# A change to a kernel

A Trainium2 kernel in Tile for eight cores. Each change is traced through the code before it is run; then its result is given, and at the end why.

## The inputs

From the reference program:

~~~python
kernel_name = 'mk_adaln_d1_jaxref_r4_85f897'
~~~

The reference program's inputs, by name, type and shape, before any split over the cores:

~~~text
L0_attn_x: bfloat16 [1, 2048, 1024]
L0_attn_Wq: bfloat16 [1024, 1024]
L0_attn_Wk: bfloat16 [1024, 256]
L0_attn_Wv: bfloat16 [1024, 256]
L0_attn_Wo: bfloat16 [1024, 1024]
L0_ffn_route_w: bfloat16 [8, 1024]
L0_ffn_A: bfloat16 [8, 16, 1024]
L0_ffn_Bw: bfloat16 [8, 1024, 16]
L0_c: bfloat16 [1, 1024]
L0_wmod: bfloat16 [1024, 6144]
~~~

## The kernel

This version passes the check below.

~~~python
from contextlib import ExitStack
import numpy as np
import concourse.bass as bass
from concourse import mybir
F32 = mybir.dt.float32
BF = mybir.dt.bfloat16
FP16 = mybir.dt.float16
U32 = mybir.dt.uint32
ACT = mybir.ActivationFunctionType
ALU = mybir.AluOpType
AX = mybir.AxisListType
ET = mybir.EngineType
PSUM = bass.MemoryType.PSUM
GROUPS = [list(range(8))]
MESH = ("core_a", "core_b", "hbm")
SCALE = 1.0 / float(np.sqrt(32.0))
STAND = 3.3 / (0.7978845608 * 32.0)
NC = 8
CT = 256
TK = 32
def input_shard_spec():
    return {
        "L0_attn_Wq": (None, MESH),
        "L0_attn_Wk": (None, MESH),
        "L0_attn_Wv": (None, MESH),
    }
def _tables():
    import ml_dtypes
    bf = ml_dtypes.bfloat16
    inv = (1.0 / 500000.0 ** (np.arange(0, 32, 2, dtype=np.float32) / 32)).astype(np.float32)
    fr = np.outer(np.arange(2048, dtype=np.float32), inv).astype(np.float32)
    c, s = np.cos(fr), np.sin(fr)
    cc = np.concatenate([c, c], 1).reshape(16, 128, 32).transpose(1, 0, 2)
    ss = np.concatenate([s, s], 1).reshape(16, 128, 32).transpose(1, 0, 2)
    rope = np.stack([cc, ss], 2).reshape(128, 16 * 2 * 32).astype(np.float16)
    eye = np.eye(128, dtype=np.float32)
    i = np.arange(128)
    pm = 0.25 * np.concatenate([i[:, None] // 4 == i[None, :] // 4, i[:, None] % 32 == i[None, :] % 32], 1)
    pm = np.ascontiguousarray(pm).astype(np.float32)
    cmask = np.where(i[None, :] <= i[:, None], 0.0, -3e38).astype(np.float32)
    iota = np.tile(np.arange(8, dtype=np.float32), (128, 1))
    f32c = np.ascontiguousarray(np.concatenate([eye, cmask, iota], 1)).astype(np.float32)
    km = np.where(i[None, :] < i[:, None], -1e30, 0.0)
    bfc = np.concatenate([km, eye], 1).astype(bf)
    return dict(rope=rope, pm=pm, f32c=f32c, bfc=bfc, eyeh=eye.astype(np.float16))
def kernel(tc, ins, outs):
    nc = tc.nc
    tb = {k: nc.inline_tensor(v, name="k_" + k) for k, v in _tables().items()}
    with ExitStack() as st:
        _body(tc, nc, ins, outs[0], tb, st)
def _after(tc, inst, dep):
    tc.add_manual_dep(inst.ins, dep.ins.name, mybir.DependencyInfo(
        mybir.DependencyClass.Sync, mybir.DependencyReason.DATA), reason="order")
def _body(tc, nc, ins, out, tb, st):
    x = ins["L0_attn_x"]
    cst = st.enter_context(tc.sbuf_pool(name="cst", bufs=1))
    big = st.enter_context(tc.sbuf_pool(name="big", bufs=1))
    wk = st.enter_context(tc.sbuf_pool(name="wk", bufs=3))
    ppool = st.enter_context(tc.sbuf_pool(name="pp", bufs=6))
    ps_s = st.enter_context(tc.tile_pool(name="ps_s", bufs=2, space=PSUM))
    ps_v = st.enter_context(tc.tile_pool(name="ps_v", bufs=1, space=PSUM))
    ps_m = st.enter_context(tc.tile_pool(name="ps_m", bufs=3, space=PSUM))
    def mm(shape, dt, name):
        return ps_m.tile(shape, dt, tag="mm", name=name)
    nc.scalar.preload_act_table_set("natural_log_exp_and_others")
    pid = nc.sync.partition_id()
    cb_ = cst.tile([128, 8], BF, name="c_in")
    nc.scalar.dma_start(out=cb_[:], in_=ins["L0_c"][0, :].rearrange("(p k) -> p k", k=8))
    wm = big.tile([128, 6, 8, 128], BF, name="wm")
    wmv = ins["L0_wmod"].rearrange("(p k) (m c) -> p k m c", k=8, m=6)
    def load_wm(m):
        return nc.sync.dma_start(out=wm[:, m], in_=wmv[:, :, m, bass.ds(pid * 128, 128)])
    xo = big.tile([128, NC, 256], BF, name="xo")
    xv = x[0].rearrange("(c s) (h d) -> h s c d", c=NC, h=4)
    xa = big.tile([128, NC, 256], BF, name="xa")
    xav = x[0].rearrange("(c r t) (h f) -> r (t h) c f", c=NC, r=8, h=4)
    nc.sync.dma_start(out=xa[:, 0, :], in_=xav[bass.ds(pid, 1), :, 0, :].rearrange("o p f -> (o p) f"))
    load_wm(1)
    load_wm(0)
    pmt = cst.tile([128, 2, 128], F32, name="pmt")
    nc.scalar.dma_start(out=pmt[:].rearrange("p a b -> p (a b)"), in_=tb["pm"][:, :])
    idh = cst.tile([128, 128], FP16, name="idh")
    nc.scalar.dma_start(out=idh[:], in_=tb["eyeh"][:, :])
    wqkv = big.tile([128, 8, 192], BF, name="wqkv")
    nc.sync.dma_start(out=wqkv[:, :, 0:128], in_=ins["L0_attn_Wq"].rearrange("(k p) n -> p k n", p=128))
    nc.sync.dma_start(out=wqkv[:, :, 128:160], in_=ins["L0_attn_Wk"].rearrange("(k p) n -> p k n", p=128))
    nc.sync.dma_start(out=wqkv[:, :, 160:192], in_=ins["L0_attn_Wv"].rearrange("(k p) n -> p k n", p=128))
    nc.sync.dma_start(out=xa[:, 1:NC, :], in_=xav[bass.ds(pid, 1), :, 1:NC, :].rearrange("o p c f -> (o p) c f"))
    rope = cst.tile([128, 16, 2, 32], FP16, name="rope")
    nc.sync.dma_start(out=rope[:].rearrange("p t a d -> p (t a d)"), in_=tb["rope"][:, :])
    fc = cst.tile([128, 264], F32, name="fc")
    nc.sync.dma_start(out=fc[:], in_=tb["f32c"][:, :])
    bfc = cst.tile([128, 256], BF, name="bfc")
    nc.sync.dma_start(out=bfc[:], in_=tb["bfc"][:, :])
    eyef, cmask, iota8 = fc[:, 0:128], fc[:, 128:256], fc[:, 256:264]
    kmask, idb = bfc[:, 0:128], bfc[:, 128:256]
    wo = big.tile([128, 8, 1024], BF, name="wo")
    an = big.tile([128, 1024], BF, name="an")
    rn = big.tile([8, 1024], BF, name="rn")
    bwn = big.tile([128, 8, 8, 16], BF, name="bwn")
    def late1(dep):
        for m in (2, 4, 3, 5):
            _after(tc, load_wm(m), dep)
        _after(tc, nc.sync.dma_start(out=an[:], in_=ins["L0_ffn_A"].rearrange("e r d -> (e r) d")), dep)
        _after(tc, nc.sync.dma_start(out=rn[:], in_=ins["L0_ffn_route_w"][:, :]), dep)
    def late2(dep):
        for h in range(4):
            _after(tc, nc.sync.dma_start(out=xo[32 * h:32 * h + 32, :, :], in_=xv[h, bass.ds(pid * TK, TK), :, :]), dep)
        wov = ins["L0_attn_Wo"].rearrange("(k p) n -> p k n", p=128)
        for k in range(0, 8, 2):
            _after(tc, nc.sync.dma_start(out=wo[:, k:k + 2], in_=wov[:, k:k + 2]), dep)
        _after(tc, nc.sync.dma_start(out=bwn[:], in_=ins["L0_ffn_Bw"].rearrange("e (j p) r -> p e j r", p=128)), dep)
    q4s = [big.tile([128, 2, 4, 64], FP16, name=f"q4_{c}") for c in range(NC)]
    k4s = [big.tile([128, 2, 2, 64], FP16, name=f"k4_{c}") for c in range(NC)]
    V = big.tile([128, 16, 33], BF, name="V")
    ones = cst.tile([128, 128], F32, name="ones")
    onesh = cst.tile([1, 128], FP16, name="onesh")
    half = cst.tile([128, 2], F32, name="half")
    Lst = cst.tile([128, NC, 8], F32, name="Lst")
    nc.gpsimd.memset(half[:, 0:1], -0.5)
    nc.gpsimd.memset(half[:, 1:2], 0.5)
    nc.gpsimd.memset(onesh[:], 1.0)
    nc.gpsimd.memset(V[:, :, 32:33], 1.0)
    nc.gpsimd.memset(ones[:], 1.0)
    def init_qk(c):
        nc.gpsimd.memset(q4s[c][:, :, :, 32:64], 0.0)
        nc.gpsimd.memset(k4s[c][:, :, :, 32:33], 1.0)
        nc.gpsimd.memset(k4s[c][:, :, :, 33:64], 0.0)
    kT2 = big.tile([128, 2, 2048], FP16, name="kT2")
    nc.vector.memset(kT2[64:128, 0, :], 0.0)
    nc.vector.memset(kT2[0:64, 1, :], 0.0)
    for c in range(2):
        init_qk(c)
    scs = cst.tile([128, 8, 3], BF, name="scs")
    def silu_c():
        cf = cst.tile([128, 8], F32, name="cf")
        nc.vector.tensor_copy(cf[:], cb_[:])
        ce = cst.tile([128, 8], F32, name="ce")
        nc.scalar.activation(ce[:], cf[:], ACT.Exp, scale=-1.0)
        nc.vector.tensor_scalar(ce[:], ce[:], 1.0, None, op0=ALU.add)
        nc.vector.reciprocal(ce[:], ce[:])
        nc.vector.tensor_tensor(cf[:], cf[:], ce[:], op=ALU.mult)
        res = cst.tile([128, 8], F32, name="res")
        nc.vector.tensor_copy(scs[:, :, 0], cf[:])
        nc.vector.tensor_tensor(res[:], cf[:], scs[:, :, 0], op=ALU.subtract)
        nc.vector.tensor_copy(scs[:, :, 1], res[:])
        nc.vector.tensor_tensor(res[:], res[:], scs[:, :, 1], op=ALU.subtract)
        nc.vector.tensor_copy(scs[:, :, 2], res[:])
    def mods(ms, tag):
        n = len(ms)
        pm = mm([128, n, 3], F32, "pm" + tag)
        for i, m in enumerate(ms):
            for k in range(8):
                nc.tensor.matmul(pm[:, i, :], lhsT=wm[:, m, k, :], rhs=scs[:, k, :],
                                 start=(k == 0), stop=(k == 7))
        mod1 = cst.tile([128, n], F32, name="mod1" + tag)
        nc.vector.tensor_reduce(mod1[:], pm[:], axis=AX.X, op=ALU.add)
        mod = cst.tile([128, 8, n], F32, name="mod" + tag)
        with tc.collective(replica_groups=GROUPS, shared_outs=[mod[:]], sems=1, stream="m" + tag) as cc:
            (recv,) = cc.sems
            inc = cc.remote_dma_broadcast_einops(mod[:], mod1[:], remote_sem=recv, repeat="R p f -> S p R f")
            cc.wait_inc(recv, inc, acquire=[mod[:]])
        return {m: mod[:, :, i] for i, m in enumerate(ms)}
    def ln_stats(srcs, tag, w):
        n = len(srcs)
        st6 = wk.tile([128, n, 6], F32, tag="st6" + tag, name="st6" + tag)
        mv = wk.tile([128, 2, n], F32, tag="mv" + tag, name="mv" + tag)
        for i, src in enumerate(srcs):
            nc.vector.bn_stats(st6[:, i, :], src)
            nc.vector.bn_aggr(mv[:, :, i], st6[:, i, :])
        return mv
    def ln_mean(mv, tag, w):
        n = mv.shape[2]
        pl = mm([128, 2, n], F32, "pl")
        nc.tensor.matmul(pl[:].rearrange("p a n -> p (a n)"), lhsT=pmt[:, w, :], rhs=mv[:].rearrange("p a n -> p (a n)"),
                         start=True, stop=True)
        ms = wk.tile([128, 2, n], F32, tag="ms" + tag, name="ms" + tag)
        nc.vector.tensor_copy(ms[:], pl[:])
        d = wk.tile([128, n], F32, tag="d" + tag, name="d" + tag)
        nc.vector.tensor_tensor(d[:], mv[:, 0, :], ms[:, 0, :], op=ALU.subtract)
        nc.vector.tensor_tensor(d[:], d[:], d[:], op=ALU.mult)
        return ms, d
    def ln_rstd(ms, d, tag, w):
        n = d.shape[1]
        pl2 = mm([128, n], F32, "pl2")
        nc.tensor.matmul(pl2[:], lhsT=pmt[:, w, :], rhs=d[:], start=True, stop=True)
        rs = wk.tile([128, n], F32, tag="rs" + tag, name="rs" + tag)
        nc.vector.scalar_tensor_tensor(rs[:], pl2[:], 1e-5, ms[:, 1, :], op0=ALU.add, op1=ALU.add)
        nc.gpsimd.tensor_tensor(rs[:], rs[:], half[:, 0:1].to_broadcast([128, n]), op=ALU.pow)
        return rs
    def xhat(src, ms, rs, i, tag):
        xh = wk.tile([128, 256], FP16, tag="xh" + tag, name="xh" + tag, bufs=4)
        nc.vector.tensor_scalar(xh[:], src, ms[:, 0, i:i + 1], rs[:, i:i + 1], op0=ALU.subtract, op1=ALU.mult)
        return xh
    def xh_transposed(xh, dst, order):
        pt = mm([128, 2, 128], FP16, "pth")
        for k in range(2):
            nc.tensor.transpose(pt[:, k, :], xh[:, k * 128:(k + 1) * 128], idh[:])
        nc.vector.tensor_copy(dst.rearrange("p (h k) t -> p k h t", h=4),
                              pt[:].rearrange("p k (%s) -> p k h t" % order, h=4))
    gathered = set()
    hTg = [big.tile([128, 8, 8, TK], FP16, name=f"hTg{c}") for c in range(NC)]
    def ln1(cs):
        t = "n%d" % len(cs)
        mv = ln_stats([xa[:, c, :] for c in cs], t, 0)
        yield 3
        ms, d = ln_mean(mv, t, 0)
        yield 2
        rs = ln_rstd(ms, d, t, 0)
        yield 2
        xhs = [xhat(xa[:, c, :], ms, rs, i, "1") for i, c in enumerate(cs)]
        yield 2
        for i, c in enumerate(cs):
            xh = xhs[i]
            hown = big.tile([128, 8, TK], FP16, name=f"hown{c}")
            xh_transposed(xh, hown[:], "t h")
            g = hTg[c]
            with tc.collective(replica_groups=GROUPS, shared_outs=[g[:]], sems=1, stream=f"h{c % 2}") as cc:
                (recv,) = cc.sems
                inc = cc.remote_dma_broadcast_einops(g[:], hown[:], remote_sem=recv, repeat="R p k t -> S p k R t")
                cc.wait_inc(recv, inc, acquire=[g[:]])
            gathered.add(c)
            yield 1
    P = {}
    def prep_post():
        M2 = mods((2, 4, 3, 5), "b")
        def gate(raw, name):
            sg = cst.tile([128, 8], F32, name=name + "_s")
            nc.vector.tensor_scalar(sg[:], raw, 0.0, 2.0, op0=ALU.is_ge, op1=ALU.mult)
            mg = cst.tile([128, 8], F32, name=name + "_m")
            nc.vector.tensor_scalar(mg[:], raw, -1.0, None, op0=ALU.mult)
            nc.vector.tensor_tensor(mg[:], mg[:], raw, op=ALU.max)
            nc.vector.tensor_scalar(mg[:], mg[:], 0.25, None, op0=ALU.max)
            nc.vector.tensor_scalar(sg[:], sg[:], -1.0, None, op0=ALU.add)
            nc.vector.tensor_tensor(mg[:], mg[:], sg[:], op=ALU.mult)
            return mg
        arr = big.tile([128, 8, 136], BF, name="arr")
        pa = mm([128, 8, 128], BF, "pa")
        for k in range(8):
            nc.tensor.transpose(pa[:, k, :], an[:, k * 128:(k + 1) * 128], idb)
        nc.vector.tensor_copy(arr[:, :, 0:128], pa[:])
        yield 1
        pr = mm([128, 8, 8], BF, "pr")
        for k in range(8):
            nc.tensor.transpose(pr[:, k, :], rn[:, k * 128:(k + 1) * 128], idb[0:8, 0:8])
        nc.vector.tensor_copy(arr[:, :, 128:136], pr[:])
        yield 2
        ga = gate(M2[2], "ga")
        gab = big.tile([128, 256], F32, name="gab")
        pg = mm([128, 256], F32, "pg")
        for h in range(4):
            dg = wk.tile([128, 2, 128], F32, tag="dg", name="dg")
            for k in range(2):
                nc.vector.tensor_scalar(dg[:, k, :], eyef, ga[:, h * 2 + k:h * 2 + k + 1], None, op0=ALU.mult)
            yield 2
            nc.tensor.matmul(pg[32 * h:32 * h + 32, :], lhsT=ones[:, 0:32], rhs=dg[:].rearrange("p a b -> p (a b)"),
                             start=True, stop=True, tile_position=(0, 32 * h), skip_group_check=True)
        nc.vector.tensor_copy(gab[:], pg[:])
        yield 1
        cb1 = cst.tile([128, 8], F32, name="cb1")
        nc.vector.tensor_scalar(cb1[:], M2[4], 1.0, None, op0=ALU.add)
        sbh = cst.tile([128, 8], FP16, name="sbh")
        nc.vector.tensor_copy(sbh[:], M2[3])
        ar = big.tile([128, 8, 144], FP16, name="ar")
        rf = wk.tile([128, 8, 8], F32, tag="rf", name="rf")
        nc.vector.tensor_tensor(rf[:], arr[:, :, 128:136], cb1[:].unsqueeze(2).to_broadcast([128, 8, 8]), op=ALU.mult)
        nc.vector.tensor_copy(ar[:, :, 128:136], rf[:])
        nc.vector.tensor_tensor(ar[:, :, 136:144], rf[:], ar[:, :, 128:136], op=ALU.subtract)
        for k in range(8):
            nc.vector.tensor_scalar(ar[:, k, 0:128], arr[:, k, 0:128], cb1[:, k:k + 1], None, op0=ALU.mult)
        yield 1
        pb_ = mm([1, 136], F32, "pbias")
        for k in range(8):
            nc.tensor.matmul(pb_[:], lhsT=sbh[:, k:k + 1], rhs=arr[:, k, :], start=(k == 0), stop=(k == 7))
        abf = cst.tile([1, 136], F32, name="abf")
        nc.vector.tensor_copy(abf[:], pb_[:])
        ab = cst.tile([1, 144], FP16, name="ab")
        nc.vector.tensor_copy(ab[:, 0:136], abf[:])
        nc.vector.tensor_tensor(ab[:, 136:144], abf[:, 128:136], ab[:, 128:136], op=ALU.subtract)
        yield 1
        gb = gate(M2[5], "gb")
        bwr = big.tile([128, 8, 8, 16], BF, name="bwr")
        for j in range(8):
            nc.vector.tensor_scalar(bwr[:, j], bwn[:, :, j, :], gb[:, j:j + 1], None, op0=ALU.mult)
        yield 2
        pb = mm([128, 8, 128], BF, "pb")
        for j in range(8):
            nc.tensor.transpose(pb[:, j, :], bwr[:, j].rearrange("p e r -> p (e r)"), idb)
        bwg = big.tile([128, 1024], BF, name="bwg")
        nc.vector.tensor_copy(bwg[:], pb[:].rearrange("p a b -> p (a b)"))
        P.update(gab=gab, ar=ar, ab=ab, bwg=bwg)
        yield 1
    qT = big.tile([128, 2, 2048], FP16, name="qT")
    wf = big.tile([128, 8, 192], FP16, name="wf")
    wb = cst.tile([1, 192], FP16, name="wb")
    kap = cst.tile([128, 1], F32, name="kap")
    def fold_wqkv(M):
        ca1 = cst.tile([128, 8], F32, name="ca1")
        nc.vector.tensor_scalar(ca1[:], M[1], 1.0, None, op0=ALU.add)
        sah = cst.tile([128, 8], FP16, name="sah")
        nc.vector.tensor_copy(sah[:], M[0])
        for k in range(8):
            nc.vector.tensor_scalar(wf[:, k, :], wqkv[:, k, :], ca1[:, k:k + 1], None, op0=ALU.mult)
        pb = mm([1, 192], F32, "pbq")
        for k in range(8):
            nc.tensor.matmul(pb[:], lhsT=sah[:, k:k + 1], rhs=wqkv[:, k, :], start=(k == 0), stop=(k == 7))
        nc.vector.tensor_copy(wb[:], pb[:])
    def stand_scale():
        sq = cst.tile([128, 8, 32], F32, name="sq")
        nc.vector.tensor_tensor(sq[:], wf[:, :, 128:160], wf[:, :, 128:160], op=ALU.mult)
        s1 = cst.tile([128, 1], F32, name="s1")
        nc.vector.tensor_reduce(s1[:], sq[:].rearrange("p a b -> p (a b)"), axis=AX.X, op=ALU.add)
        pk = mm([128, 1], F32, "pkap")
        nc.tensor.matmul(pk[:], lhsT=ones[:], rhs=s1[:], start=True, stop=True)
        nc.vector.tensor_copy(kap[:], pk[:])
        nc.gpsimd.tensor_tensor(kap[:], kap[:], half[:, 1:2], op=ALU.pow)
        nc.vector.tensor_scalar(kap[:], kap[:], -STAND, None, op0=ALU.mult)
    def exact_block0():
        q4, k4 = q4s[0], k4s[0]
        pt = mm([128, 3, 128], FP16, "pt0")
        for p in range(2):
            nc.tensor.transpose(pt[:, p, :], q4[:, 0, 2 * p:2 * p + 2, :].rearrange("p h d -> p (h d)"), idh[:])
        nc.tensor.transpose(pt[:, 2, :], k4[:, 0].rearrange("p j d -> p (j d)"), idh[:])
        qk0 = wk.tile([128, 3, 128], FP16, tag="qk0", name="qk0")
        nc.vector.tensor_copy(qk0[:], pt[:])
        yield 1
        mx = wk.tile([128, 2, 2], F32, tag="mx", name="mx")
        pdd = [mm([128, 2, 128], F32, "s00") for j in range(2)]
        for p in range(2):
            for j in range(2):
                nc.tensor.matmul(pdd[j][:, p, :], lhsT=qk0[64 * j:64 * j + 32, p, :],
                                 rhs=qk0[64 * j:64 * j + 32, 2, :], start=True, stop=True,
                                 tile_position=(64 * j, 0))
        for j in range(2):
            sm = wk.tile([128, 2, 128], F32, tag="sm", name="sm")
            nc.vector.tensor_tensor(sm[:], pdd[j][:], cmask.unsqueeze(1).to_broadcast([128, 2, 128]), op=ALU.add)
            nc.vector.tensor_reduce(mx[:, :, j], sm[:], axis=AX.X, op=ALU.max)
        nc.vector.tensor_scalar(q4[:, 0, :, 32], mx[:].rearrange("p a j -> p (a j)"), -1.0, None, op0=ALU.mult)
    first_mm = {}
    def qkv(c):
        q4, k4 = q4s[c], k4s[c]
        ps = mm([128, 2, 192], F32, "qkv")
        def rope_of(b0, n):
            bs = slice(b0, b0 + n)
            t0 = c * 2 + b0
            A = wk.tile([128, 2, 5, 32], FP16, tag="rA", name="rA")
            B = wk.tile([128, 2, 5, 32], FP16, tag="rB", name="rB")
            src = ps[:, bs, 0:160].rearrange("p b (h d) -> p b h d", d=32)
            nc.vector.tensor_tensor(A[:, bs], src, rope[:, t0:t0 + n, 0, :].unsqueeze(2).to_broadcast([128, n, 5, 32]), op=ALU.mult)
            nc.vector.tensor_tensor(B[:, bs], src, rope[:, t0:t0 + n, 1, :].unsqueeze(2).to_broadcast([128, n, 5, 32]), op=ALU.mult)
            nc.vector.tensor_tensor(q4[:, bs, :, 0:16], A[:, bs, 0:4, 0:16], B[:, bs, 0:4, 16:32], op=ALU.subtract)
            nc.vector.tensor_tensor(q4[:, bs, :, 16:32], A[:, bs, 0:4, 16:32], B[:, bs, 0:4, 0:16], op=ALU.add)
            def kb(t, lo):
                return t[:, bs, 4:5, lo:lo + 16].to_broadcast([128, n, 2, 16])
            nc.vector.tensor_tensor(k4[:, bs, :, 0:16], kb(A, 0), kb(B, 16), op=ALU.subtract)
            nc.vector.tensor_tensor(k4[:, bs, :, 16:32], kb(A, 16), kb(B, 0), op=ALU.add)
            nc.vector.tensor_copy(V[:, t0:t0 + n, 0:32], ps[:, bs, 160:192])
        def stand_of(b0, n):
            l1 = wk.tile([128, 2, 4], F32, tag="l1", name="l1")
            nc.vector.tensor_reduce(l1[:, b0:b0 + n], q4[:, b0:b0 + n, :, 0:32], axis=AX.X, op=ALU.add,
                                    apply_absolute_value=True)
            nc.vector.tensor_scalar(q4[:, b0:b0 + n, :, 32], l1[:, b0:b0 + n], kap[:, 0:1], None, op0=ALU.mult)
        for b in range(2):
            for k in range(8):
                i = nc.tensor.matmul(ps[:, b, :],
                                     lhsT=hTg[c][:, k, 4 * b:4 * b + 4, :].rearrange("p r t -> p (r t)"),
                                     rhs=wf[:, k, :], start=(k == 0), stop=False)
                if c not in first_mm:
                    first_mm[c] = i
                if k % 2 == 1 and k < 7:
                    yield 1
            nc.tensor.matmul(ps[:, b, :], lhsT=onesh[0:1, :], rhs=wb[:], start=False, stop=True)
            if c == 0:
                rope_of(b, 1)
                if b == 1:
                    stand_of(1, 1)
                    yield 2
                    yield from exact_block0()
            elif b == 1:
                rope_of(0, 2)
                stand_of(0, 2)
            yield 1
        yield 4
        pq = mm([128, 3, 256], FP16, "pq")
        for b in range(2):
            for p in range(2):
                nc.tensor.transpose(pq[:, p, b * 128:(b + 1) * 128],
                                    q4[:, b, 2 * p:2 * p + 2, :].rearrange("p h d -> p (h d)"), idh[:])
            nc.tensor.transpose(pq[:, 2, b * 128:(b + 1) * 128], k4[:, b].rearrange("p j d -> p (j d)"), idh[:])
        nc.vector.tensor_copy(kT2[0:64, 0, c * CT:(c + 1) * CT], pq[0:64, 2, :])
        nc.vector.tensor_copy(kT2[64:128, 1, c * CT:(c + 1) * CT], pq[64:128, 2, :])
        nc.vector.tensor_copy(qT[:, :, c * CT:(c + 1) * CT], pq[:, 0:2, :])
        yield 1
    ctx = {}
    cgs = {}
    def emit_S(stp):
        c, kb = stp["k"]
        off = max(0, kb - 2 * c) * 128
        s = ps_s.tile([128, 2, 2, CT], F32, tag="s", name="s")
        diag = kb >= 2 * c
        for j in range(2):
            if diag:
                nc.tensor.matmul(s[:, j, :, off:off + 128], lhsT=idb, rhs=kmask.unsqueeze(1).to_broadcast([128, 2, 128]),
                                 start=True, stop=False, skip_group_check=True)
            nc.tensor.matmul(s[:, j, :, off:], lhsT=kT2[:, j, kb * 128:(kb + 1) * 128],
                             rhs=qT[:, :, c * CT + off:(c + 1) * CT],
                             start=not diag, stop=True, skip_group_check=True)
        Pt = ppool.tile([128, 2, 2, CT], BF, tag="P", name="P")
        nc.scalar.activation(Pt[:, :, :, off:], s[:, :, :, off:], ACT.Exp, scale=SCALE)
        stp["P"] = Pt
    def emit_PV(stp):
        c, kb = stp["k"]
        if kb == 0:
            ctx[c] = ps_v.tile([128, 2, 2, 2, 33], F32, tag="pv", name="pv")
        pv = ctx[c]
        Pt = stp["P"]
        for j in range(2):
            for p in range(2):
                for b in range(max(0, kb - 2 * c), 2):
                    nc.tensor.matmul(pv[:, j, p, b, :], lhsT=Pt[:, j, p, b * 128:(b + 1) * 128], rhs=V[:, kb, :],
                                     start=(kb == 0 and j == 0 and b == 0 and p == 0), stop=(kb == 2 * c + b),
                                     skip_group_check=True)
        if kb < 2 * c + 1:
            return
        ctxn = wk.tile([128, 2, 2, 2, 32], BF, tag="ctxn", name="ctxn")
        L = Lst[:, c, :].rearrange("p (j q b) -> p j q b", j=2, q=2)
        nc.vector.tensor_copy(L, pv[:, :, :, :, 32])
        rc = wk.tile([128, 2, 2, 2], F32, tag="rc", name="rc")
        nc.vector.reciprocal(rc[:], L)
        for j in range(2):
            nc.vector.tensor_tensor(ctxn[:, :, :, j, :].rearrange("t b p d -> t p b d"), pv[:, j, :, :, 0:32],
                                    rc[:, j].unsqueeze(3).to_broadcast([128, 2, 2, 32]), op=ALU.mult)
        ctx[c] = ctxn
    def send_ctx(c):
        ctxn = ctx[c]
        pc = mm([128, CT], BF, "pc")
        for b in range(2):
            nc.tensor.transpose(pc[:, b * 128:(b + 1) * 128], ctxn[:, b].rearrange("p a b d -> p (a b d)"), idb)
        ctxT = wk.tile([128, 8, TK], BF, tag="ctxT", name="ctxT")
        nc.vector.tensor_copy(ctxT[:].rearrange("p s t -> p (s t)"), pc[:])
        cg = big.tile([128, 8, TK], BF, name=f"cg{c}")
        with tc.collective(replica_groups=GROUPS, shared_outs=[cg[:]], sems=1, stream=f"a{c % 2}") as cc:
            (recv,) = cc.sems
            inc = cc.remote_dma_broadcast_einops(cg[:], ctxT[:], remote_sem=recv, rearrange="R p S t -> S p R t")
            cc.wait_inc(recv, inc, acquire=[cg[:]])
        cgs[c] = cg
    def post(c):
        cg = cgs[c]
        gab, ar, ab, bwg = P["gab"], P["ar"], P["ab"], P["bwg"]
        w = mm([128, 256], F32, "w")
        for r in range(8):
            for n in range(4):
                nc.tensor.matmul(w[32 * n:32 * n + 32, :], lhsT=cg[:, r, :], rhs=wo[:, r, n * 256:(n + 1) * 256],
                                 start=(r == 0), stop=(r == 7), tile_position=(0, 32 * n), skip_group_check=True)
            if r == 3:
                yield 1
        x1 = wk.tile([128, 256], F32, tag="x1", name="x1")
        nc.vector.tensor_tensor(x1[:], w[:], gab[:], op=ALU.mult)
        nc.vector.tensor_tensor(x1[:], x1[:], xo[:, c, :], op=ALU.add)
        mv = ln_stats([x1[:]], "2", 1)
        yield 3
        ms, d = ln_mean(mv, "2", 1)
        yield 2
        rs = ln_rstd(ms, d, "2", 1)
        xh = xhat(x1[:], ms, rs, 0, "2")
        yield 3
        h2 = wk.tile([128, 8, TK], FP16, tag="h2", name="h2")
        xh_transposed(xh, h2[:], "h t")
        yield 2
        pr = mm([TK, 144], F32, "pr2")
        for k in range(8):
            nc.tensor.matmul(pr[:], lhsT=h2[:, k, :], rhs=ar[:, k, :], start=(k == 0), stop=False)
        nc.tensor.matmul(pr[:], lhsT=onesh[0:1, 0:TK], rhs=ab[:], start=False, stop=True)
        lg = wk.tile([TK, 16], F32, tag="lg", name="lg")
        nc.vector.tensor_copy(lg[:], pr[:, 128:144])
        nc.vector.tensor_tensor(lg[:, 0:8], lg[:, 0:8], lg[:, 8:16], op=ALU.add)
        m8 = wk.tile([TK, 8], F32, tag="m8", name="m8")
        nc.vector.max(m8[:], lg[:, 0:8])
        i8 = wk.tile([TK, 8], U32, tag="i8", name="i8")
        nc.vector.max_index(i8[:], m8[:], lg[:, 0:8])
        ix = wk.tile([TK, 1], F32, tag="ix", name="ix")
        nc.vector.tensor_copy(ix[:], i8[:, 0:1])
        rw = wk.tile([TK, 8], F32, tag="rw", name="rw")
        nc.vector.tensor_scalar(rw[:], iota8[0:TK], ix[:, 0:1], m8[:, 0:1], op0=ALU.is_equal, op1=ALU.mult)
        wh = wk.tile([TK, 8, 16], BF, tag="wh", name="wh")
        nc.vector.tensor_tensor(wh[:], pr[:, 0:128].rearrange("p (e r) -> p e r", r=16),
                                rw[:].unsqueeze(2).to_broadcast([TK, 8, 16]), op=ALU.mult)
        yield 4
        pw = mm([128, TK], BF, "pw")
        nc.tensor.transpose(pw[:], wh[:].rearrange("p e r -> p (e r)"), idb[0:TK, 0:TK])
        whT = wk.tile([128, TK], BF, tag="whT", name="whT")
        nc.vector.tensor_copy(whT[:], pw[:])
        yield 2
        po = mm([128, 256], F32, "po")
        for n in range(4):
            nc.tensor.matmul(po[32 * n:32 * n + 32, :], lhsT=whT[:], rhs=bwg[:, n * 256:(n + 1) * 256],
                             start=True, stop=True, tile_position=(0, 32 * n), skip_group_check=True)
        x2 = wk.tile([128, 256], BF, tag="x2", name="x2")
        nc.vector.tensor_tensor(x2[:], po[:], x1[:], op=ALU.add)
        og = big.tile([128, 8, 256], BF, name=f"og{c % 4}", tag=f"og{c % 4}")
        with tc.collective(replica_groups=GROUPS, shared_outs=[og[:]], sems=1, stream=f"o{c % 2}") as cc:
            (recv,) = cc.sems
            inc = cc.remote_dma_broadcast_einops(og[:], x2[:], remote_sem=recv, repeat="R p f -> S p R f")
            cc.wait_inc(recv, inc, acquire=[og[:]])
        for h in range(4):
            eng = nc.scalar if (c == NC - 1 and h % 2) else nc.sync
            eng.dma_start(out=out[0, c * CT:(c + 1) * CT, h * 256:(h + 1) * 256].rearrange("(r t) d -> t r d", t=TK),
                          in_=og[32 * h:32 * h + 32])
        yield 1
    def run(*gens):
        for g in gens:
            for _ in g:
                pass
    l0 = ln1([0])
    next(l0)
    silu_c()
    next(l0)
    next(l0)
    next(l0)
    M1 = mods((0, 1), "a")
    run(l0)
    fold_wqkv(M1)
    stand_scale()
    for c in range(2, NC):
        init_qk(c)
    junk = ps_v.tile([128, 512], F32, tag="pv", name="junk")
    for _ in range(10):
        nc.tensor.matmul(junk[:], lhsT=idh[:], rhs=wf[:, 0:2, :].rearrange("p a b -> p (a b)"), start=True, stop=True)             if False else nc.tensor.matmul(junk[:, 0:384], lhsT=idb, rhs=wqkv[:, 0:2, :].rearrange("p a b -> p (a b)"),
                                           start=True, stop=True)
    steps = [dict(k=(c, kb)) for c in range(NC) for kb in range(2 * c + 2)]
    tasks = [("l1", lambda: ln1([1, 2, 3])), ("q0", lambda: qkv(0)), ("q1", lambda: qkv(1)),
             ("l4", lambda: ln1([4, 5, 6, 7])), ("q2", lambda: qkv(2)), ("q3", lambda: qkv(3)),
             ("pp", prep_post), ("q4", lambda: qkv(4)), ("p0", lambda: post(0)), ("q5", lambda: qkv(5)),
             ("p1", lambda: post(1)), ("p2", lambda: post(2)), ("q6", lambda: qkv(6)), ("p3", lambda: post(3)),
             ("q7", lambda: qkv(7)), ("p4", lambda: post(4)), ("p5", lambda: post(5)), ("p6", lambda: post(6))]
    sent = {}
    done = set()
    active = []
    LA = 2
    pe = [0.0]
    mm0 = nc.tensor.matmul
    def startable(name, i):
        if name[0] == "q":
            return int(name[1:]) in gathered
        if name[0] == "p" and name != "pp":
            return "pp" in done and sent.get(int(name[1:]), 10 ** 6) + 4 <= i
        return True
    def cost():
        return 0
    def advance(a, i):
        try:
            a[2] = i + next(a[1])
        except StopIteration:
            active.remove(a)
            done.add(a[0])
    def fill(i, budget):
        n = 0
        while n < budget:
            k = 0
            while k < len(tasks) and len(active) < 3:
                if startable(tasks[k][0], i):
                    nm, f = tasks.pop(k)
                    active.append([nm, f(), i])
                else:
                    k += 1
                    if k > 2:
                        break
            a = next((a for a in active if a[2] <= i), None)
            if a is None:
                return
            advance(a, i)
            n += 1
    def force(name):
        if name[0] == "q" and int(name[1:]) not in gathered:
            force("l1" if int(name[1:]) < 4 else "l4")
        while name not in done:
            a = next((a for a in active if a[0] == name), None)
            if a is None:
                k = next(k for k, t in enumerate(tasks) if t[0] == name)
                nm, f = tasks.pop(k)
                a = [nm, f(), 0]
                active.append(a)
            advance(a, 0)
    for i in range(-14, 0):
        fill(i, 2)
    late1(first_mm[0])
    emitted = 0
    for i, s in enumerate(steps):
        c = s["k"][0]
        while emitted < min(len(steps), i + 1 + LA):
            force("q%d" % steps[emitted]["k"][0])
            if steps[emitted]["k"] == (3, 0):
                late2(first_mm[3])
            emit_S(steps[emitted])
            emitted += 1
        fill(i, 2)
        emit_PV(s)
        if i + 1 == len(steps) or steps[i + 1]["k"][0] != c:
            send_ctx(c)
            sent[c] = i
    while active or tasks:
        force((active[0][0] if active else tasks[0][0]))
    run(post(NC - 1))
~~~

## The check

Each version is built for the chip and then run in the instruction-level simulator with its race detector on. The run must end, and the outputs must be finite and agree with the reference within bounds. A version can fail by a data race, a semaphore race, a deadlock, NaN or inf, wrong values, a read of memory that it has not written, or a refusal by the build. The simulator fills memory that was never written with NaN and refuses most reads of bytes that still belong to an earlier tile. Tile gives a tile its slot at its first write; tiles of one tag take their slots in the order in which the code first writes them, while other ready work may be reordered; a deadlock over slots is found when the kernel is built.

## Change 1, to the kernel above

~~~diff
--- before.py
+++ after.py
@@ -511,6 +511,7 @@
         for g in gens:
             for _ in g:
                 pass
+    st.enter_context(tc.manual_schedule(engines={ET.PE, ET.Activation, ET.DVE, ET.Pool, ET.SP}))
     l0 = ln1([0])
     next(l0)
     silu_c()
~~~

### Trace

1. One hunk, one line: before `l0 = ln1([0])` it enters `tc.manual_schedule(engines={ET.PE, ET.Activation, ET.DVE, ET.Pool, ET.SP})` on the exit stack, so it covers everything traced afterwards. No buffer, bank, tag, shape or index changes. The name and its argument say that these five engines keep the order in which the code writes their instructions; the builder's source is not printed.

2. What this removes: until now ready work on one engine could pass blocked work. With fixed queues, an instruction waiting for a slot holds up everything written after it on its engine. Data edges and `_after` edges all point from earlier code to later code, so they cannot close a cycle. Slot waits can: a new tile's first write may need a reader that stands later in the code.

3. Question: do the simple pools close? `ps_s` has 2 slots, and `emit_S` writes the matmuls and the exp that reads them together. `ps_v` has 1 slot, and `pv` for chunk c+1 begins after chunk c's reads. `ppool` has 6 slots and LA=2 keeps about 3 alive. `junk` has no reader. These close.

4. Tags shared between interleaved generators remain: `xh1` (`bufs=4`) and `mm` (3 banks). The order comes from `fill(i, 2)` for i = -14..-1. At i=-14 the tasks are l1, q0, q1, l4. l1 starts; q0 starts (0 is in `gathered` after `run(l0)`); q1 is not startable, so k=1; l4 returns True and starts. Active: l1, q0, l4.

5. Advances by hand, two at most per i:
   - -14: l1 stats (next -11), q0 first matmuls.
   - -13: q0, l4 stats (next -10).
   - -12: q0.
   - -11: l1 `ln_mean` (next -9), q0 finishes b=0.
   - -10: q0, l4 `ln_mean` (next -8).
   - -9: l1 `ln_rstd` (next -7), q0.
   - -8: q0, l4 `ln_rstd` (next -6).
   - -7: l1 writes three `xh1` tiles (next -5); q0 finishes b=1, rope and stand, `yield 2`.
   - -6: l4 writes four `xh1` tiles.
   - -5: l1 transposes c=1 and copies; q0 `exact_block0` writes `pt0` and copies `qk0`.
   - -4: l1 transposes c=2 and copies; q0 writes `pdd`.
   - -3: l1 transposes c=3.

6. `xh1` slots: t0 is l0's tile, t1..t3 are l1's, t4..t7 are l4's. At i=-6 t1..t3 are live and their only readers, the PE transposes, stand later in the code. t4 takes t0's slot; t5 waits for t1, t6 for t2, t7 for t3.

7. Is that already a cycle? Not yet, because PE is another queue. The c=1 transposes need only t1, written at -7, and an `mm` bank. q0's `ps` was read by DVE at -7, so the banks are free. They run and t5 proceeds. Then `pt0` takes a second bank: its q4/k4 inputs were written by DVE at -7 or earlier. The c=2 transposes take the third bank; t2 is released and t6 proceeds.

8. t7 waits for the c=3 transposes. Before them on PE stand the `pdd` matmuls, which read `qk0`. Its copy `nc.vector.tensor_copy(qk0[:], pt[:])` is written at -5, behind t7 on DVE. So DVE waits at t7 for PE, and PE waits at `pdd` for DVE. The Trainium skill states that the VectorE queue is strict FIFO and that TensorE matmuls stay in program order, so the hardware offers no way past.

9. Does it depend on `pdd` alone? No. All three `mm` banks (c=1, `pt0`, c=2) await DVE copies written after t7. The c=3 transposes could get no bank even without `pdd`. Both routes lead to the same cycle.

10. Correction to the scope of step 2: the unmodified version escapes because those copies may pass the blocked t7 on DVE; tag order only fixes first writes within one tag. The added line takes exactly that freedom away.

11. Later places: x1 allows 3 concurrent posts against `bufs=3`, which closes; three generators each holding an `mm` tile would add another risk, but the cycle at i=-4 comes first. Nothing alters values or operand legality.

12. Forecast: a slot cycle between DVE and PE, from code order alone and independent of timing, met at the build. The residual doubt is only whether the added line truly fixes every engine's order.

Verdict before the run: it deadlocks (chance of passing: 10 in 100).

### Result

The version deadlocked.

~~~text
concourse.bass_interp.DeadlockException: Deadlock detected!
Tile xh1_415 (needed by I-416, InstTensorScalarPtr from kernel.py::193) is waiting for a slot of tag 'xh1' (without tag= or offset=, a tile's tag is its name) of pool 'wk' (bufs=4); all of that tag's slots are held by xh1_392, xh1_409, xh1_411, xh1_413.
If the tiles on a line above must be live at the same time, raise bufs= for their tag or give some of them another tag.
Core 0, ins I-421, InstTensorCopy from kernel.py::199 deadlocked waiting for instruction I-416, InstTensorScalarPtr from kernel.py::193 to start in instruction I-421
Core 0, ins I-425, InstRemoteDMABroadcastHostgenTriggerAnt from kernel.py::220 deadlocked waiting for instruction I-421, InstTensorCopy from kernel.py::199 to complete in instruction I-425
Core 0, ins I-426, InstRemoteWaitInc from kernel.py::221 deadlocked waiting for instruction I-425, InstRemoteDMABroadcastHostgenTriggerAnt from kernel.py::220 to complete in instruction I-426
Core 0, ins I-432, InstTensorCopy from kernel.py::325 deadlocked waiting for instruction I-421, InstTensorCopy from kernel.py::199 to start in instruction I-432
Core 0, ins I-437, InstTensorCopy from kernel.py::199 deadlocked waiting for instruction I-432, InstTensorCopy from kernel.py::325 to start in instruction I-437
Core 0, ins I-438, InstRemoteDMABroadcastHostgenTriggerAnt from kernel.py::218 deadlocked waiting for instruction I-426, InstRemoteWaitInc from kernel.py::221 to start in instruction I-438
Core 0, ins I-439, InstRegisterAlu from kernel.py::218 deadlocked waiting for instruction I-438, InstRemoteDMABroadcastHostgenTriggerAnt from kernel.py::218 to start in instruction I-439
Core 0, ins I-440, InstRemoteDMABroadcastHostgenTriggerAnt from kernel.py::220 deadlocked waiting for instruction I-437, InstTensorCopy from kernel.py::199 to complete in instruction I-440
[cut]
~~~

## Trying a fix

Step 8 found it: xh1_415, written by I-416, is t7, and the slots are held by xh1_392 (t3) and xh1_409, xh1_411, xh1_413 (t4 to t6). I-421, I-432 and I-437 are the copies behind I-416. Overlapping generators can be made to hold fewer xh1 and mm tiles; the message is cut.

~~~diff
--- before.py
+++ after.py
@@ -559,5 +559,5 @@
         while n < budget:
             k = 0
-            while k < len(tasks) and len(active) < 3:
+            while k < len(tasks) and len(active) < 2:
                 if startable(tasks[k][0], i):
                     nm, f = tasks.pop(k)
~~~

With two active generators, l4 starts after l1 has ended, so at most four xh1 tiles live. It also closes a hidden fault: at i=11, pg and the ps tiles of q4 and q5 would fill all three mm banks before pc. Now two held tiles leave pc or a forced qkv one. Memory is unchanged, pp starts after late1, and p0 follows late2. The remaining risk is cross-core semaphore ordering under fixed queues. Chance of passing: 77 in 100.

The patched version passed the check.

The patched version passed; it was not run on a chip. It cures the fault: l4's `xhat` writes now come after l1's transposes, with all five engines still in written order. It gives up the overlap of a third generator in `fill`, though `force` can still add one. No run tested the block counted at i=11 on its own, so that second fault is not proven.

## Why change 1 failed

The rule, from the code and the message: with `tc.manual_schedule` over all five engines, each engine keeps written order, so a DVE write that waits for a slot holds back every later DVE instruction. The unmodified kernel has the same `xhat` lines and slot counts; there, ready DVE copies could pass the blocked write.

On a chip. The build stops while the instructions are being ordered, so no program exists and nothing reaches a chip.

The trace in hindsight. The forecast of the trace and its cause were right. Steps 5, 6 and 8 decided it. Step 9 also holds: the transposes of c=1, `pt0` and those of c=2 fill the three `mm` banks. The printed lines of the message show the held slots and the blocked DVE copies; the PE half of the cycle is read from the code.

Step 7 is false in one detail: "its q4/k4 inputs were written by DVE at -7 or earlier". In block 0, which `pt0` reads, columns 32 to 63 come from `nc.gpsimd.memset` in `init_qk`; those writes stand earlier still, so the finding stands.

The result settles step 12's doubt whether the added line fixes DVE order. Step 11's further `mm` risk was not reached in the failing run. Recounted from the code, it would come at i=11, where `pc` would be a fourth live tile; the patched version bounds that count at three.

To carry over. When a change fixes each engine's written order over interleaved generators, count for each shared tag the tiles that are live at once in that order. Then check whether the releasing reader needs something written later on the blocked engine. Count on past the first block, for another tag may run out later.
